# Attention mask and bf16 identity constants: loaded as fp32, staged in two probability buffers, converted on the Vector engine

A Trainium2 kernel in raw Bass, reviewed for correctness before it was run.

## The reference

~~~python
import numpy as np
import jax
import jax.numpy as jnp
def _softmax(x, axis=-1):
    return jax.nn.softmax(x, axis=axis)
def _gelu(x):
    return jax.nn.gelu(x, approximate=True)
def _silu(x):
    return jax.nn.silu(x)
def _sigmoid(x):
    return jax.nn.sigmoid(x)
def _layernorm(x, axis=-1, eps=1e-05):
    m = jnp.mean(x, axis=axis, keepdims=True)
    v = jnp.var(x, axis=axis, keepdims=True)
    return (x - m) / jnp.sqrt(v + eps)
def _scatter_add(tgt, idx, src, axis=0):
    return tgt.at[idx].add(src)
def _segment_sum(src, seg, n):
    return jax.ops.segment_sum(src, seg, n)
kernel_name = 'mk_seq_preln_d1_jaxref_r4_fe9ed5'
def setup_inputs(seed: int=0):
    np.random.seed(seed)
    _w = jnp.asarray
    def _L0_attn_setup():
        import jax, jax.numpy as jnp
        import numpy as np
        MODEL_DIM = 256
        NUM_HEADS = 16
        HEAD_DIM = MODEL_DIM // NUM_HEADS
        WINDOW_SIZE = 64
        BATCH = 1
        SEQ_LEN = 1024
        def local_causal_bias(seq_len, window_size, dtype):
            i = jnp.arange(seq_len)[:, None]
            j = jnp.arange(seq_len)[None, :]
            allowed = (j <= i) & (j > i - window_size)
            neg_inf = jnp.array(-jnp.inf, dtype=dtype)
            return jnp.where(allowed, jnp.array(0.0, dtype=dtype), neg_inf)
        key = jax.random.key(seed)
        k_h, k_q, k_k, k_v, k_o = jax.random.split(key, 5)
        s = 1.0 / np.sqrt(MODEL_DIM)
        hidden = jax.random.normal(k_h, (BATCH, SEQ_LEN, MODEL_DIM), dtype=jnp.float32)
        Wq = jax.random.normal(k_q, (MODEL_DIM, MODEL_DIM), dtype=jnp.float32) * s
        Wk = jax.random.normal(k_k, (MODEL_DIM, MODEL_DIM), dtype=jnp.float32) * s
        Wv = jax.random.normal(k_v, (MODEL_DIM, MODEL_DIM), dtype=jnp.float32) * s
        Wo = jax.random.normal(k_o, (MODEL_DIM, MODEL_DIM), dtype=jnp.float32) * s
        return {'hidden': hidden, 'Wq': Wq, 'Wk': Wk, 'Wv': Wv, 'Wo': Wo}
    _L0_attn_in = _L0_attn_setup()
    def _L0_ffn_setup():
        import jax, jax.numpy as jnp
        import numpy as np
        EPS = 1e-05
        def _quantize(W):
            gamma = jnp.mean(jnp.abs(W))
            return jnp.clip(jnp.round(W / (gamma + EPS)), -1.0, 1.0)
        key = jax.random.key(seed)
        k_x, k_w1, k_b1, k_w2, k_b2 = jax.random.split(key, 5)
        n_embd = 256
        d_ff = 4 * n_embd
        B, S = (4, 1024)
        bound1 = 1.0 / np.sqrt(n_embd)
        bound2 = 1.0 / np.sqrt(d_ff)
        x = jax.random.normal(k_x, (B, S, n_embd), dtype=jnp.float32)
        W1 = jax.random.uniform(k_w1, (d_ff, n_embd), jnp.float32, -bound1, bound1)
        b1 = jax.random.uniform(k_b1, (d_ff,), jnp.float32, -bound1, bound1)
        W2 = jax.random.uniform(k_w2, (n_embd, d_ff), jnp.float32, -bound2, bound2)
        b2 = jax.random.uniform(k_b2, (n_embd,), jnp.float32, -bound2, bound2)
        return {'x': x, 'W1': W1, 'b1': b1, 'W2': W2, 'b2': b2}
    _L0_ffn_in = _L0_ffn_setup()
    _d = {'L0_attn_hidden': _L0_attn_in['hidden'], 'L0_attn_Wq': _L0_attn_in['Wq'], 'L0_attn_Wk': _L0_attn_in['Wk'], 'L0_attn_Wv': _L0_attn_in['Wv'], 'L0_attn_Wo': _L0_attn_in['Wo'], 'L0_ffn_W1': _L0_ffn_in['W1'], 'L0_ffn_b1': _L0_ffn_in['b1'], 'L0_ffn_W2': _L0_ffn_in['W2'], 'L0_ffn_b2': _L0_ffn_in['b2']}
    _x0 = _d['L0_attn_hidden']
    _d['L0_attn_hidden'] = jax.random.normal(jax.random.fold_in(jax.random.key(seed), 1), (4, 2048, 256), dtype=_x0.dtype)
    del _x0
    return _d
def reference(L0_attn_hidden, L0_attn_Wq, L0_attn_Wk, L0_attn_Wv, L0_attn_Wo, L0_ffn_W1, L0_ffn_b1, L0_ffn_W2, L0_ffn_b2):
    def _L0_attn_ref(hidden, Wq, Wk, Wv, Wo):
        import jax, jax.numpy as jnp
        import numpy as np
        MODEL_DIM = 256
        NUM_HEADS = 16
        HEAD_DIM = MODEL_DIM // NUM_HEADS
        WINDOW_SIZE = 64
        BATCH = 1
        SEQ_LEN = 1024
        def local_causal_bias(seq_len, window_size, dtype):
            i = jnp.arange(seq_len)[:, None]
            j = jnp.arange(seq_len)[None, :]
            allowed = (j <= i) & (j > i - window_size)
            neg_inf = jnp.array(-jnp.inf, dtype=dtype)
            return jnp.where(allowed, jnp.array(0.0, dtype=dtype), neg_inf)
        B, S, D = hidden.shape
        def proj(x, W):
            y = jnp.einsum('bsd,ed->bse', x, W)
            return y.reshape(B, S, NUM_HEADS, HEAD_DIM).transpose(0, 2, 1, 3)
        q = proj(hidden, Wq)
        k = proj(hidden, Wk)
        v = proj(hidden, Wv)
        scale = 1.0 / np.sqrt(HEAD_DIM)
        bias = local_causal_bias(S, WINDOW_SIZE, hidden.dtype)
        scores = jnp.einsum('bhqd,bhkd->bhqk', q, k) * scale + bias
        attn = jax.nn.softmax(scores, axis=-1)
        out = jnp.einsum('bhqk,bhkd->bhqd', attn, v)
        out = out.transpose(0, 2, 1, 3).reshape(B, S, D)
        return jnp.einsum('bsd,ed->bse', out, Wo)
    def _L0_ffn_ref(x, W1, b1, W2, b2):
        import jax, jax.numpy as jnp
        import numpy as np
        EPS = 1e-05
        def _quantize(W):
            gamma = jnp.mean(jnp.abs(W))
            return jnp.clip(jnp.round(W / (gamma + EPS)), -1.0, 1.0)
        Wq1 = _quantize(W1)
        Wq2 = _quantize(W2)
        h = jax.nn.relu(jnp.einsum('bsd,fd->bsf', x, Wq1) + b1)
        out = jnp.einsum('bsf,df->bsd', h, Wq2) + b2
        return out
    x = L0_attn_hidden
    x = x + _L0_attn_ref(_layernorm(x, axis=-1), L0_attn_Wq, L0_attn_Wk, L0_attn_Wv, L0_attn_Wo)
    x = x + _L0_ffn_ref(_layernorm(x, axis=-1), L0_ffn_W1, L0_ffn_b1, L0_ffn_W2, L0_ffn_b2)
    return x
_drawn_inputs = setup_inputs
def setup_inputs(seed=0):
    import zlib
    import numpy as np
    out = dict(_drawn_inputs(seed))
    spreads = {}
    factors = {'L0_ffn_b1': 22.137, 'L0_ffn_b2': 64.0}
    for name, (base, spread) in spreads.items():
        noise = np.random.default_rng([zlib.crc32(name.encode()), seed]).standard_normal(out[name].shape)
        drawn = base * np.exp(spread * noise) if base else spread * noise
        out[name] = jnp.asarray(drawn.astype(out[name].dtype))
    for name, factor in factors.items():
        out[name] = (out[name] * factor).astype(out[name].dtype)
    return out
~~~

## The kernel before

This version passed the check below.

~~~python
import concourse.bass as bass
from concourse import mybir
from contextlib import ExitStack
TOK, D, F = 8192, 256, 1024
CH = 512
NCH = TOK // CH
PER_BATCH = 2048 // CH
NQ = NCH * 16
NEG = -1e30
class Queue:
    def __init__(self, sem):
        self.sem, self.ops, self.count, self.seen = sem, [], 0, {}
    def do(self, fn, after=(), signal=True):
        waits = []
        for tok in after:
            if tok is None:
                continue
            sem, value = tok
            if self.seen.get(id(sem), 0) < value:
                self.seen[id(sem)] = value
                waits.append((sem, value))
        if signal:
            self.count += 1
        self.ops.append((waits, fn, (self.sem, 1) if signal else None))
        return (self.sem, self.count) if signal else None
    def dma(self, fn, sem, after=()):
        waits = []
        for tok in after:
            if tok is None:
                continue
            s, value = tok
            if self.seen.get(id(s), 0) < value:
                self.seen[id(s)] = value
                waits.append((s, value))
        self.ops.append((waits, fn, (sem, 16)))
    def wait(self, tok):
        self.ops.append(([tok], None, None))
    def emit(self, eng):
        for waits, fn, inc in self.ops:
            for sem, value in waits:
                eng.wait_ge(sem, value)
            if fn is not None:
                ins = fn(eng)
                if inc is not None:
                    ins.then_inc(inc[0], inc[1])
class Ring:
    def __init__(self, bufs):
        self.bufs, self.n, self.freed = bufs, 0, [()] * len(bufs)
    def take(self):
        i = self.n % len(self.bufs)
        self.n += 1
        return i, self.bufs[i], self.freed[i]
    def free(self, i, *toks):
        self.freed[i] = toks
def build(nc, x_d, wq_d, wk_d, wv_d, wo_d, w1_d, b1_d, w2_d, b2_d, identf_d, identb_d, mask_d, maskf_d, lorow_d, out_d):
    f32, f32r, f16, b16 = mybir.dt.float32, mybir.dt.float32r, mybir.dt.float16, mybir.dt.bfloat16
    ALU, ACT, AX = mybir.AluOpType, mybir.ActivationFunctionType, mybir.AxisListType
    x_t = x_d.rearrange("b s d -> (b s) d").rearrange("(c t p) d -> c p t d", p=128, t=4)
    out_t = out_d.rearrange("b s d -> (b s) d").rearrange("(c t p) d -> c p t d", p=128, t=4)
    with ExitStack() as ctx:
        def sb(name, shape, dt):
            return ctx.enter_context(nc.sbuf_tensor(name, shape, dt))
        def sem(name):
            return ctx.enter_context(nc.semaphore(name))
        PE, DVE, SC, PL, SP = (Queue(sem(n)) for n in ("s_pe", "s_dve", "s_act", "s_pool", "s_sp"))
        identf = sb("identf", [128, 128], f32)
        identb = sb("identb", [128, 128], b16)
        mask = sb("mask", [128, 384], b16)
        maskf = sb("maskf", [128, 384], b16)
        lorow = sb("lorow", [128, 1], f32)
        mhalf = sb("mhalf", [128, 4], f32)
        onesf = sb("onesf", [128, 128], f32)
        ones = sb("ones", [64, 256], f32r)
        wT = {n: [sb(f"w{n}{p}", [128, 2, 512 if n in "qk" else 256], f32r) for p in "hl"] for n in "qkvo"}
        w1T = sb("w1T", [128, 2, F], f32r)
        w2T = sb("w2T", [128, 8, D], f32r)
        b1p = sb("b1p", [64, F], f32r)
        b2p = sb("b2p", [64, D], f32r)
        NX = 4
        xs = [sb(f"x{i}", [128, 4, D], f32) for i in range(NX)]
        xn = {s: sb(f"xn{s}", [128, t, D], f32) for s, t in (("A", 4), ("C", 2))}
        xT = {s: [sb(f"xT{s}{p}", [128, 2, 128 * t], f32r) for p in "hl"] for s, t in (("A", 4), ("C", 2))}
        st = {s: sb(f"st{s}", [128, 4, 6], f32) for s in "AC"}
        mv = {s: sb(f"mv{s}", [128, 4, 2], f32) for s in "AC"}
        ve = {s: sb(f"ve{s}", [128, 4], f32) for s in "AC"}
        rstd = {s: sb(f"rstd{s}", [128, 4], f32) for s in "AC"}
        qtmp = sb("qtmp", [128, CH], f16)
        qs = [sb(f"qs{i}", [128, 4, CH], f16) for i in range(2)]
        qbd = [sb(f"qbd{i}", [128, 16, 4, 32], f16) for i in range(2)]
        kh = [sb(f"kh{i}", [128, 4, 64 + CH], f16) for i in range(2)]
        kl = [sb(f"kl{i}", [128, 4, 64 + CH], f16) for i in range(2)]
        vd = [sb(f"vd{p}", [128, 4, 4, 4, 16], f16) for p in "hl"]
        vb = [sb(f"vb{i}", [128, 18, 4, 2, 4, 16], f16) for i in range(2)]
        pr = Ring([sb(f"p{i}", [128, 384], f32) for i in range(3)])
        pt = Ring([sb(f"pt{i}", [128, 384], f32) for i in range(2)])
        negm = Ring([sb(f"negm{i}", [128, 4], f32) for i in range(4)])
        rsum = Ring([sb(f"rsum{i}", [128, 4], f32) for i in range(4)])
        rden = Ring([sb(f"rden{i}", [128, 4], f32) for i in range(4)])
        th = [sb(f"th{i}", [128, 1600], f16) for i in range(2)]
        tl = [sb(f"tl{i}", [128, 1600], f16) for i in range(2)]
        osum = sb("osum", [128, 2, CH], f32)
        oT = [sb(f"oT{p}", [128, 2, CH], f32r) for p in "hl"]
        hT = [sb(f"hT{p}", [128, 8, CH // 2], f32r) for p in "hl"]
        banks = [ctx.enter_context(nc.psum_tensor(f"ps{i}", [128, 512], f32)) for i in range(8)]
        sring = Ring(banks[0:3])
        pvring = Ring(banks[3:4])
        wring = Ring(banks[4:8])
        s_x = [sem(f"s_x{i}") for i in range(NX)]
        s_c = sem("s_c")
        s_w = {n: sem(f"s_w{n}") for n in "qkvo12"}
        s_b = sem("s_b")
        s_out = sem("s_out")
        nat = {n: xs[2 + i // 2][:, 2 * (i % 2):2 * (i % 2) + 2, :] for i, n in enumerate("qkvo")}
        n1 = vb[0][:, 0:8].rearrange("p a b c d e -> p (a b c d e)").bitcast(f32).rearrange("p (a b) -> p a b", b=256)
        n2 = vb[1][:, 0:8].rearrange("p a b c d e -> p (a b c d e)").bitcast(f32).rearrange("p (a b) -> p a b", b=1024)
        bt = osum[0:64, :, :].rearrange("p a b -> p (a b)")
        bt2 = xn["C"][0:64, 0, :]
        bh = hT[0][0:64, :, :].rearrange("p a b -> p (a b)")
        bl = hT[1][0:64, :, :].rearrange("p a b -> p (a b)")
        x_tok = {}
        def load_x(ch, after=()):
            SP.dma(lambda e: e.dma_start(xs[ch % NX][:, :, :], x_t[ch]), s_x[ch % NX], after)
            x_tok[ch] = (s_x[ch % NX], 16 * (ch // NX + 1))
        def const(dst, src, s):
            SP.dma(lambda e: e.dma_start(dst, src), s)
        t_zero = [PL.do(lambda e: e.memset(bt, 0.0)), PL.do(lambda e: e.memset(bt2, 0.0))]
        load_x(0)
        for d, s in ((identf[:, :], identf_d), (identb[:, :], identb_d), (mask[:, :], mask_d),
                     (maskf[:, :], maskf_d), (lorow[:, :], lorow_d)):
            const(d, s, s_c)
        t_const = (s_c, 16 * 5)
        for n, d in zip("qkvo", (wq_d, wk_d, wv_d, wo_d)):
            const(nat[n], d.rearrange("(t p) d -> p t d", p=128), s_w[n])
        load_x(1)
        const(n1, w1_d.rearrange("(t p) d -> p t d", p=128), s_w["1"])
        const(n2, w2_d.rearrange("(t p) f -> p t f", p=128), s_w["2"])
        for r in (0, 32):
            SP.dma(lambda e, r=r: e.dma_start(bt[r:r + 1, :], b1_d.rearrange("(a n) -> a n", a=1)), s_b, t_zero)
            SP.dma(lambda e, r=r: e.dma_start(bt2[r:r + 1, :], b2_d.rearrange("(a n) -> a n", a=1)), s_b, t_zero)
        t_bias = (s_b, 64)
        t_mhalf = DVE.do(lambda e: e.memset(mhalf[:, :], -0.5))
        t_onesf = DVE.do(lambda e: e.memset(onesf[:, :], 1.0))
        for c in range(2):
            t_ones = DVE.do(lambda e, c=c: e.tensor_copy(ones[:, 128 * c:128 * c + 128], onesf[0:64, :]), [t_onesf])
        t_z = []
        for i in range(2):
            t_z.append(DVE.do(lambda e, i=i: e.memset(qbd[i][:, :, :, :].rearrange("p a b c -> p (a b c)").bitcast(f32), 0.0)))
        t_z.append(DVE.do(lambda e: e.memset(kh[1][:, :, :].rearrange("p a b -> p (a b)").bitcast(f32), 0.0)))
        t_z.append(DVE.do(lambda e: e.memset(kl[1][:, :, :].rearrange("p a b -> p (a b)").bitcast(f32), 0.0)))
        last = {}
        below = xn["A"][:, 0:2, :].rearrange("p a b -> p (a b)")
        def weight(n, scale):
            for t in range(2):
                i, bank, freed = wring.take()
                for c in range(2):
                    tok = PE.do(lambda e, c=c, t=t, bank=bank: e.transpose(
                        bank[:, c * 128:(c + 1) * 128], nat[n][:, c, t * 128:(t + 1) * 128], identf[:, :]),
                        [t_const, (s_w[n], 16), *freed])
                src, hd, ld = bank[:, 0:256], wT[n][0][:, t, :], wT[n][1][:, t, :]
                if n in "qk":
                    src = src.rearrange("p (h d) -> p h d", d=16).unsqueeze(2).to_broadcast([128, 16, 2, 16])
                    hd, ld = (x.rearrange("p (h v d) -> p h v d", v=2, d=16) for x in (hd, ld))
                hi = SC.do(lambda e, src=src, hd=hd: e.activation(hd, src, ACT.Copy, scale=scale), [tok])
                if scale != 1.0:
                    mul = DVE.do(lambda e, t=t, bank=bank: e.tensor_scalar(below[:, 0:256], bank[:, 0:256], scale, None, ALU.mult), [tok, hi, last.get("below")])
                    src = below[:, 0:256].rearrange("p (h d) -> p h d", d=16).unsqueeze(2).to_broadcast([128, 16, 2, 16])
                else:
                    mul = None
                lo = DVE.do(lambda e, src=src, hd=hd, ld=ld: e.tensor_tensor(ld, src, hd.bitcast(f32), ALU.subtract),
                            [tok, hi, mul])
                if mul:
                    last["below"] = lo
                wring.free(i, lo)
            return lo
        t_wt = {}
        for n, s in (("q", 0.25), ("k", 1.0), ("v", 1.0), ("o", 1.0)):
            t_wt[n] = weight(n, s)
        t_nat = t_wt["o"]
        gpart = sb("gpart", [128, 2, 8], f32)
        gsum = sb("gsum", [128, 2], f32)
        thr = sb("thr", [128, 2], f32)
        nthr = sb("nthr", [128, 2], f32)
        t_part = [
            DVE.do(lambda e: e.tensor_reduce(gpart[:, 0, :], n1, AX.X, ALU.add, apply_absolute_value=True), [(s_w["1"], 16)]),
            DVE.do(lambda e: e.tensor_reduce(gpart[:, 1, :], n2.rearrange("p a (b c) -> p (a b) c", c=256), AX.X, ALU.add,
                                             apply_absolute_value=True), [(s_w["2"], 16)])]
        t_gs = DVE.do(lambda e: e.tensor_reduce(gsum[:, :], gpart[:, :, :], AX.X, ALU.add), t_part)
        i, bank, freed = wring.take()
        t_gt = PE.do(lambda e, bank=bank: e.matmul(bank[:, 0:2], onesf[:, 0:128], gsum[:, :], start=True, stop=True),
                     [t_gs, t_onesf, *freed])
        t_thr = DVE.do(lambda e, bank=bank: e.tensor_scalar(thr[:, :], bank[:, 0:2], 1.0 / (D * F), 1e-5, ALU.mult, ALU.add), [t_gt])
        wring.free(i, t_thr)
        t_nthr = DVE.do(lambda e: e.tensor_scalar(nthr[:, :], thr[:, :], -0.5, None, ALU.mult), [t_thr])
        t_thr = DVE.do(lambda e: e.tensor_scalar(thr[:, :], thr[:, :], 0.5, None, ALU.mult), [t_nthr])
        def ternary(dst, col, sources, loaded):
            i, bank, freed = wring.take()
            for c, src in enumerate(sources):
                tok = PE.do(lambda e, c=c, src=src: e.transpose(bank[:, c * 128:(c + 1) * 128], src, identf[:, :]),
                            [t_const, loaded, *freed])
            t_b = DVE.do(lambda e: e.tensor_scalar(below[:, :], bank[:, :], nthr[:, col:col + 1], None, ALU.is_lt), [tok, t_thr, last.get("below")])
            t_q = DVE.do(lambda e: e.scalar_tensor_tensor(out=dst, in0=bank[:, :], scalar=thr[:, col:col + 1],
                                                          in1=below[:, :], op0=ALU.is_gt, op1=ALU.subtract), [t_b])
            wring.free(i, t_q)
            last["below"] = t_q
            return t_q
        for t in range(2):
            for f in range(0, 8, 4):
                t_w1 = ternary(w1T[:, t, f * 128:(f + 4) * 128], 0,
                               [n1[:, f + c, t * 128:(t + 1) * 128] for c in range(4)], (s_w["1"], 16))
        for f in range(0, 8, 2):
            t_w2 = ternary(w2T[:, f:f + 2, :].rearrange("p a b -> p (a b)"), 1,
                           [n2[:, c % 2, (f + c // 2) * 128:(f + c // 2 + 1) * 128] for c in range(4)], (s_w["2"], 16))
        t_bp = []
        for src, dst, n in ((bt, b1p, F), (bt2, b2p, D)):
            t0 = DVE.do(lambda e, dst=dst: e.memset(dst[:, :].bitcast(f32), 0.0))
            t1 = DVE.do(lambda e, src=src, n=n: e.tensor_copy(bh[:, 0:n], src), [t_bias, *t_bp])
            t2 = DVE.do(lambda e, src=src, n=n: e.tensor_tensor(bl[:, 0:n], src, bh[:, 0:n].bitcast(f32), ALU.subtract), [t1])
            DVE.do(lambda e, dst=dst, n=n: e.tensor_copy(dst[0:1, :], bh[0:1, 0:n].bitcast(f32)), [t0, t1])
            t_bp = [DVE.do(lambda e, dst=dst, n=n: e.tensor_copy(dst[32:33, :], bl[32:33, 0:n].bitcast(f32)), [t2])]
        t_z.append(DVE.do(lambda e: e.memset(vb[0][:, :].rearrange("p a b c d e -> p (a b c d e)").bitcast(f32), 0.0), [t_w1, t_part[0]]))
        t_z.append(DVE.do(lambda e: e.memset(vb[1][:, :].rearrange("p a b c d e -> p (a b c d e)").bitcast(f32), 0.0), [t_w2, t_part[1]]))
        t_init = t_z[-1]
        for ch in (2, 3):
            load_x(ch, [t_nat])
        def norm_T(s, src, nt, ready):
            toks = []
            for t in range(nt):
                a = DVE.do(lambda e, t=t: e.bn_stats(st[s][:, t, :], src[:, t, :]), [*ready, last.get("mv" + s)])
                toks.append(a)
            yield
            for t in range(nt):
                b = DVE.do(lambda e, t=t: e.bn_aggr(mv[s][:, t, :], st[s][:, t, :]), [toks[t]])
            c = PL.do(lambda e: e.tensor_scalar(ve[s][:, 0:nt], mv[s][:, 0:nt, 1], 1e-5, None, ALU.add), [b])
            c = PL.do(lambda e: e.tensor_tensor(rstd[s][:, 0:nt], ve[s][:, 0:nt], mhalf[:, 0:nt], ALU.pow), [c, t_mhalf])
            yield
            for t in range(nt):
                d = DVE.do(lambda e, t=t: e.tensor_scalar(
                    xn[s][:, t, :], src[:, t, :], mv[s][:, t, 0:1], rstd[s][:, t:t + 1], ALU.subtract, ALU.mult),
                    [c, last.get("xn" + s), t_bp[0]])
            last["mv" + s] = d
            yield
            kk = 4 // nt
            for k in range(0, 2, kk):
                i, bank, freed = wring.take()
                for j in range(kk):
                    for t in range(nt):
                        at = (j * nt + t) * 128
                        tok = PE.do(lambda e, t=t, kj=k + j, at=at, bank=bank: e.transpose(
                            bank[:, at:at + 128], xn[s][:, t, kj * 128:(kj + 1) * 128], identf[:, :]), [d, *freed])
                hd, ld = (xT[s][p][:, k:k + kk, :].rearrange("p a b -> p (a b)") for p in range(2))
                hi = SC.do(lambda e, hd=hd, bank=bank: e.activation(hd, bank[:, :], ACT.Copy),
                           [tok, last.get("xT" + s), t_bp[0]])
                lo = DVE.do(lambda e, hd=hd, ld=ld, bank=bank: e.tensor_tensor(
                    ld, bank[:, :], hd.bitcast(f32), ALU.subtract), [hi, last.get("xT" + s)])
                wring.free(i, lo)
                yield
            last["xn" + s] = tok
            last["xT" + s + "w"] = lo
        PARTS = ((0, 0), (1, 0), (0, 1))
        ready_q, ready_k, ready_v = {}, {}, {}
        s_last, pv_last, qbd_last = {}, {}, {}
        def stage_a(ch):
            b = ch % 2
            yield from norm_T("A", xs[ch % NX], 4, [x_tok[ch]])
            t_x = last["xTAw"]
            for g in range(4):
                for n in "qk":
                    i, bank, freed = wring.take()
                    m = 0
                    for wp, xp in PARTS:
                        for k in range(2):
                            lhs = wT[n][wp][:, k, 128 * g:128 * g + 128]
                            tok = PE.do(lambda e, lhs=lhs, xp=xp, k=k, m=m, bank=bank: e.matmul(
                                bank[:, :], lhs, xT["A"][xp][:, k, :], start=(m == 0), stop=(m == 5)),
                                [t_x, t_wt[n], *freed])
                            m += 1
                    if n == "q":
                        a = SC.do(lambda e, bank=bank: e.activation(qtmp[:, :], bank[:, :], ACT.Copy, scale=lorow[:, 0:1]),
                                  [tok, last.get("qtmp"), t_const])
                        d = DVE.do(lambda e, g=g, bank=bank: e.tensor_tensor(
                            qs[b][:, g, :], bank[:, :], qtmp[:, :], ALU.subtract), [a, qbd_last.get(ch - 2)])
                        last["qtmp"] = d
                        ready_q[ch, g] = d
                    else:
                        a = SC.do(lambda e, g=g, bank=bank: e.activation(kh[b][:, g, 64:], bank[:, :], ACT.Copy),
                                  [tok, s_last.get(ch - 2), last.get(("kc", ch - 1)), t_init])
                        d = DVE.do(lambda e, g=g, bank=bank: e.tensor_tensor(
                            kl[b][:, g, 64:], bank[:, :], kh[b][:, g, 64:], ALU.subtract), [a, s_last.get(ch - 2)])
                    wring.free(i, d)
                    yield
            for kk in (kh, kl):
                d = DVE.do(lambda e, kk=kk: e.tensor_copy(kk[b][:, :, 0:64], kk[1 - b][:, :, CH:CH + 64]),
                           [d, s_last.get(ch - 2), t_init])
            last["kc", ch] = d
            ready_k[ch] = d
            yield
            for u in range(2):
                i, bank, freed = wring.take()
                for t in range(2):
                    m = 0
                    for wp, xp in PARTS:
                        for k in range(2):
                            tok = PE.do(lambda e, wp=wp, xp=xp, k=k, m=m, t=t, u=u, bank=bank: e.matmul(
                                bank[:, t * 256:(t + 1) * 256],
                                xT["A"][xp][:, k, (2 * u + t) * 128:(2 * u + t + 1) * 128], wT["v"][wp][:, k, :],
                                start=(m == 0), stop=(m == 5)), [t_x, t_wt["v"], *freed])
                            m += 1
                hi_v = vd[0][:, 2 * u:2 * u + 2].rearrange("p t g h d -> p (t g h d)")
                lo_v = vd[1][:, 2 * u:2 * u + 2].rearrange("p t g h d -> p (t g h d)")
                a = SC.do(lambda e, hi_v=hi_v, bank=bank: e.activation(hi_v, bank[:, :], ACT.Copy), [tok, last.get("vd")])
                d = DVE.do(lambda e, hi_v=hi_v, lo_v=lo_v, bank=bank: e.tensor_tensor(lo_v, bank[:, :], hi_v, ALU.subtract),
                           [a, last.get("vd")])
                wring.free(i, d)
                yield
            last["xTA"] = tok
            pa = pv_last.get(ch - 2)
            t_c = DVE.do(lambda e: e.tensor_copy(vb[b][:, 0:2].rearrange("p c g v h d -> p (c g v h d)"),
                                                 vb[1 - b][:, 16:18].rearrange("p c g v h d -> p (c g v h d)")),
                         [pa, t_init, last.get("vs1")])
            last["vc"] = t_c
            n = 0
            for half in range(2):
                for c in range(4):
                    for h in range(4):
                        eng, key = (DVE, "vs0") if n % 2 else (SC, "vs1")
                        dst = vb[b][32 * h:32 * h + 32, 2 + c:18:4, :, half, h, :]
                        src = vd[half][32 * c:32 * c + 32, :, :, h, :]
                        if eng is DVE:
                            tok = DVE.do(lambda e, dst=dst, src=src: e.tensor_copy(dst, src), [d, pa, t_init])
                        else:
                            tok = SC.do(lambda e, dst=dst, src=src: e.activation(dst, src, ACT.Copy), [d, pa, t_init, t_c])
                        last[key] = tok
                        n += 1
                        if n % 8 == 0:
                            yield
            t_j = DVE.do(lambda e: e.memset(gsum[:, 0:1], 0.0), [last["vs1"]])
            last["vd"] = t_j
            ready_v[ch] = t_j
        qb = Ring(qbd)
        q_buf = {}
        def build_q(ch, g):
            i, buf, freed = qb.take()
            q_buf[ch, g] = i
            for h in range(4):
                d = DVE.do(lambda e, h=h: e.tensor_copy(
                    buf[32 * h:32 * h + 32, :, h, :],
                    qs[ch % 2][32 * h:32 * h + 32, g, :].rearrange("p (a b) -> p a b", b=32)),
                    [ready_q[ch, g], t_init, *freed])
            ready_q[ch, g, "bd"] = d
            qbd_last[ch] = d
        quad = {}
        def scores(n):
            ch, g, iq = n // 16, n // 4 % 4, n % 4
            i, bank, freed = sring.take()
            q = quad[n] = {"s": i, "bank": bank}
            first = ch % PER_BATCH == 0 and iq == 0
            buf = qbd[q_buf[ch, g]]
            PE.do(lambda e: e.matmul(bank[:, 0:384], identb[:, :], (maskf if first else mask)[:, :], start=True, stop=False,
                                     skip_group_check=True), [t_const, *freed], signal=False)
            for u in range(4):
                blk = 4 * iq + u
                for m, kk in enumerate((kh, kl)):
                    tok = PE.do(lambda e, u=u, blk=blk, kk=kk, m=m: e.matmul(
                        bank[:, 96 * u:96 * u + 96], buf[:, blk, :, :].rearrange("p h q -> p (h q)"),
                        kk[ch % 2][:, g, 32 * blk:32 * blk + 96], start=False, stop=(m == 1 and u == 3),
                        skip_group_check=True), [ready_q[ch, g, "bd"], ready_k[ch]], signal=(u == 3 and m == 1))
            q["tok"] = tok
            if iq == 3:
                qb.free(q_buf[ch, g], tok)
                s_last[ch] = tok
        def maxes(n):
            q = quad[n]
            i, nm, freed = negm.take()
            q["nm"], q["nmi"] = nm, i
            q["max"] = DVE.do(lambda e: e.tensor_reduce(
                nm[:, :], q["bank"][:, 0:384].rearrange("p (a b) -> p a b", b=96), AX.X, ALU.max, negate=True),
                [q["tok"], *freed])
        def exps(n):
            q = quad[n]
            pi, p, pf = pr.take()
            ri, r, rf = rsum.take()
            q["p"], q["pi"], q["r"], q["ri"] = p, pi, r, ri
            for u in range(4):
                tok = SC.do(lambda e, u=u: e.activation(
                    p[:, 96 * u:96 * u + 96], q["bank"][:, 96 * u:96 * u + 96], ACT.Exp, bias=q["nm"][:, u:u + 1],
                    accum_out=r[:, u:u + 1]), [q["max"], *pf, *rf], signal=(u == 3))
            q["exp"] = tok
            sring.free(q["s"], tok)
            negm.free(q["nmi"], tok)
        def normalise(n):
            q = quad[n]
            i, rd, freed = rden.take()
            a = DVE.do(lambda e: e.reciprocal(rd[:, :], q["r"][:, :]), [q["exp"], *freed])
            rsum.free(q["ri"], a)
            p3 = q["p"][:, :].rearrange("p (a b) -> p a b", b=96)
            q["norm"] = PL.do(lambda e: e.tensor_tensor(
                p3, p3, rd[:, :].unsqueeze(2).to_broadcast([128, 4, 96]), ALU.mult), [a])
            rden.free(i, q["norm"])
        def transposes(n):
            q = quad[n]
            i, t, freed = pt.take()
            q["t"], q["ti"] = t, i
            q["tr"] = DVE.do(lambda e: e.transpose(t[:, :], q["p"][:, :]), [q["norm"], *freed])
            pr.free(q["pi"], q["tr"])
        def split(n):
            q = quad[n]
            g, iq = n // 4, n % 4
            hi, lo = (x[g % 2][:, 384 * iq:384 * iq + 384] for x in (th, tl))
            a = SC.do(lambda e: e.activation(hi, q["t"][:, :], ACT.Copy), [q["tr"], last.get(("pv", g - 2))])
            q["lo"] = PL.do(lambda e: e.tensor_tensor(lo, q["t"][:, :], hi, ALU.subtract), [a, last.get(("pv", g - 2))])
            pt.free(q["ti"], q["lo"])
        def values(n):
            ch, g, gg = n // 16, n // 4 % 4, n // 4
            i, bank, freed = pvring.take()
            vbuf = vb[ch % 2]
            first = True
            for c in range(-2, 16):
                i0, i1 = max(c, 0), min(c + 3, 16)
                off, k = 64 * i0 + 32 * c + 64, i1 - i0
                lhs = vbuf[:, c + 2, g].rearrange("p v h d -> p (v h d)")
                for tt in (th, tl):
                    rhs = tt[gg % 2][:, off:off + 64 * k].rearrange("p (a b) -> p a b", b=64)[:, :, 0:32]
                    tok = PE.do(lambda e, lhs=lhs, rhs=rhs, i0=i0, i1=i1, first=first, c=c: e.matmul(
                        bank[:, 32 * i0:32 * i1], lhs, rhs, start=first, stop=(c == 15), skip_group_check=True),
                        [quad[n]["lo"], ready_v[ch], *freed])
                    first = False
            last["pv", gg] = tok
            pv_last[ch] = tok
            base = 64 * (g % 2)
            dst = osum[base:base + 64, g // 2, :]
            a = SC.do(lambda e: e.activation(dst, bank[64:128, :], ACT.Copy), [tok, last.get("osum"), t_bp[0]])
            d = DVE.do(lambda e: e.tensor_tensor(dst, bank[0:64, :], dst, ALU.add), [a])
            pvring.free(i, d)
            if g % 2:
                t = g // 2
                hi = SC.do(lambda e: e.activation(oT[0][:, t, :], osum[:, t, :], ACT.Copy), [d, last.get("oT")])
                lo = DVE.do(lambda e: e.tensor_tensor(oT[1][:, t, :], osum[:, t, :], oT[0][:, t, :].bitcast(f32), ALU.subtract),
                            [hi, last.get("oT")])
                last["osum_next"] = lo
                last["oTw", ch] = lo
                if t == 1:
                    last["osum"] = lo
            for m in range(n - 3, n + 1):
                del quad[m]
        def stage_c(ch):
            x = xs[ch % NX]
            for u in range(2):
                x2 = x[:, 2 * u:2 * u + 2, :].rearrange("p a b -> p (a b)")
                i, bank, freed = wring.take()
                for t in range(2):
                    m = 0
                    for wp, xp in PARTS:
                        for k in range(2):
                            tok = PE.do(lambda e, wp=wp, xp=xp, k=k, m=m, t=t, u=u, bank=bank: e.matmul(
                                bank[:, t * 256:(t + 1) * 256],
                                oT[xp][:, k, (2 * u + t) * 128:(2 * u + t + 1) * 128], wT["o"][wp][:, k, :],
                                start=(m == 0), stop=(m == 5)), [last["oTw", ch], t_wt["o"], *freed])
                            m += 1
                last["oT"] = tok
                d = DVE.do(lambda e, x2=x2, bank=bank: e.tensor_tensor(x2, bank[:, :], x2, ALU.add), [tok, last["mvA"]])
                wring.free(i, d)
                yield
                yield from norm_T("C", x[:, 2 * u:2 * u + 2, :], 2, [d])
                t_x = last["xTCw"]
                for f in range(0, 8, 2):
                    i, bank, freed = wring.take()
                    for j in range(2):
                        ff, o = slice((f + j) * 128, (f + j + 1) * 128), slice(j * 256, j * 256 + 256)
                        PE.do(lambda e, ff=ff, o=o, bank=bank: e.matmul(bank[:, o], b1p[:, ff], ones[:, 0:256],
                                                                        start=True, stop=False),
                              [t_bp[0], t_ones, *freed], signal=False)
                        for xp in range(2):
                            for k in range(2):
                                tok = PE.do(lambda e, ff=ff, o=o, xp=xp, k=k, bank=bank: e.matmul(
                                    bank[:, o], w1T[:, k, ff], xT["C"][xp][:, k, :],
                                    start=False, stop=(xp + k == 2)), [t_x, t_w1])
                    hd, ld = (hT[p][:, f:f + 2, :].rearrange("p a b -> p (a b)") for p in range(2))
                    a = SC.do(lambda e, hd=hd, bank=bank: e.activation(hd, bank[:, :], ACT.Relu), [tok, last.get("hT"), t_bp[0]])
                    d = DVE.do(lambda e, hd=hd, ld=ld, bank=bank: e.scalar_tensor_tensor(
                        out=ld, in0=bank[:, :], scalar=0.0, in1=hd.bitcast(f32),
                        op0=ALU.max, op1=ALU.subtract), [a, last.get("hT")])
                    wring.free(i, d)
                    yield
                last["xTC"] = tok
                t_h = d
                i, bank, freed = wring.take()
                for t in range(2):
                    o = slice(t * 256, (t + 1) * 256)
                    PE.do(lambda e, o=o, bank=bank: e.matmul(bank[:, o], ones[:, 0:128], b2p[:, :], start=True, stop=False),
                          [t_bp[0], t_ones, *freed], signal=False)
                    for f in range(8):
                        for hp in range(2):
                            tok = PE.do(lambda e, t=t, o=o, f=f, hp=hp, bank=bank: e.matmul(
                                bank[:, o], hT[hp][:, f, t * 128:(t + 1) * 128], w2T[:, f, :],
                                start=False, stop=(f == 7 and hp == 1)), [t_h, t_w2])
                    if t == 0:
                        yield
                last["hT"] = tok
                d = DVE.do(lambda e, x2=x2, bank=bank: e.tensor_tensor(x2, bank[:, :], x2, ALU.add), [tok])
                wring.free(i, d)
                yield
            SP.dma(lambda e: e.dma_start(out_t[ch], x[:, :, :]), s_out, [d])
            if ch + NX < NCH:
                load_x(ch + NX, [(s_out, 16 * (ch + 1))])
        for _ in stage_a(0):
            pass
        build_q(0, 0)
        a_gen, c_gens = None, []
        n = 0
        while n < NQ or c_gens or n < NQ + 12:
            ch, k = n // 16, n % 16
            if k == 0 and ch + 1 < NCH:
                a_gen = stage_a(ch + 1)
            if n < NQ:
                scores(n)
                maxes(n)
                exps(n)
            if 0 <= n - 1 < NQ:
                normalise(n - 1)
            if 0 <= n - 2 < NQ:
                transposes(n - 2)
            if 0 <= n - 3 < NQ:
                split(n - 3)
            if 0 <= n - 4 < NQ and (n - 4) % 4 == 3:
                values(n - 4)
                if (n - 4) % 16 == 15:
                    c_gens.append(stage_c((n - 4) // 16))
            for _ in range(2):
                if a_gen is not None and next(a_gen, 0) == 0:
                    a_gen = None
            for _ in range(2):
                if c_gens and next(c_gens[0], 0) == 0:
                    c_gens.pop(0)
            if n % 4 == 1 and n // 4 + 1 < NQ // 4:
                if k == 13:
                    while a_gen is not None and next(a_gen, 0) != 0:
                        pass
                    a_gen = None
                build_q((n // 4 + 1) // 4, (n // 4 + 1) % 4)
            n += 1
        SP.wait((s_out, 16 * NCH))
        block = ctx.enter_context(nc.Block())
        @block.sync
        def _(eng):
            SP.emit(eng)
        @block.gpsimd
        def _(eng):
            PL.emit(eng)
        @block.scalar
        def _(eng):
            SC.emit(eng)
        @block.vector
        def _(eng):
            DVE.emit(eng)
        @block.tensor
        def _(eng):
            PE.emit(eng)
_INS = ["L0_attn_hidden", "L0_attn_Wq", "L0_attn_Wk", "L0_attn_Wv", "L0_attn_Wo",
        "L0_ffn_W1", "L0_ffn_b1", "L0_ffn_W2", "L0_ffn_b2"]
def _constants():
    import ml_dtypes
    import numpy as np
    q = np.arange(128)[:, None, None] % 32
    u = np.arange(4)[None, :, None]
    k = np.arange(96)[None, None, :]
    seen = (k <= q + 64) & (k > q) & (u >= 0)
    inside = 32 * u - 64 + k >= 0
    mask = np.where(seen, 0.0, NEG).astype(ml_dtypes.bfloat16).reshape(128, 384)
    maskf = np.where(seen & inside, 0.0, NEG).astype(ml_dtypes.bfloat16).reshape(128, 384)
    lorow = ((np.arange(128) % 32) >= 16).astype(np.float32)[:, None]
    return {"identf": np.eye(128, dtype=np.float32), "identb": np.eye(128).astype(ml_dtypes.bfloat16),
            "mask": mask, "maskf": maskf, "lorow": lorow}
def kernel(**inputs):
    import numpy as np
    import concourse.bacc as bacc
    from concourse.bass_utils import run_bass_kernel_spmd
    nc = bacc.Bacc("TRN2", target_bir_lowering=False, num_devices=1)
    arrays, args = {}, []
    for name, a in [(n, inputs[n]) for n in _INS] + list(_constants().items()):
        a = np.ascontiguousarray(a)
        arrays[f"in_{name}"] = a
        args.append(nc.dram_tensor(f"in_{name}", a.shape, mybir.dt.from_np(a.dtype), kind="ExternalInput").ap())
    out = nc.dram_tensor("out", (4, 2048, 256), mybir.dt.float32, kind="ExternalOutput").ap()
    build(nc, *args, out)
    r = run_bass_kernel_spmd(nc, [arrays], core_ids=[0])
    return r.results[0]["out"]
~~~

## The change

The kernel should no longer need bfloat16 arrays from the host. The two attention masks arrive as fp32 and are staged in the first two buffers of the `pr` ring, which are idle during set-up. The Vector engine then casts them to the bf16 tiles `mask` and `maskf`, and makes `identb` from `identf`. The score matmuls wait on the last of these casts, and the two staging buffers return to their ring with that cast as the release token.

~~~diff
--- before.py
+++ after.py
@@ -51,9 +51,9 @@
         self.n += 1
         return i, self.bufs[i], self.freed[i]
     def free(self, i, *toks):
         self.freed[i] = toks
-def build(nc, x_d, wq_d, wk_d, wv_d, wo_d, w1_d, b1_d, w2_d, b2_d, identf_d, identb_d, mask_d, maskf_d, lorow_d, out_d):
+def build(nc, x_d, wq_d, wk_d, wv_d, wo_d, w1_d, b1_d, w2_d, b2_d, identf_d, mask_d, maskf_d, lorow_d, out_d):
     f32, f32r, f16, b16 = mybir.dt.float32, mybir.dt.float32r, mybir.dt.float16, mybir.dt.bfloat16
     ALU, ACT, AX = mybir.AluOpType, mybir.ActivationFunctionType, mybir.AxisListType
     x_t = x_d.rearrange("b s d -> (b s) d").rearrange("(c t p) d -> c p t d", p=128, t=4)
     out_t = out_d.rearrange("b s d -> (b s) d").rearrange("(c t p) d -> c p t d", p=128, t=4)
@@ -124,12 +124,11 @@
         def const(dst, src, s):
             SP.dma(lambda e: e.dma_start(dst, src), s)
         t_zero = [PL.do(lambda e: e.memset(bt, 0.0)), PL.do(lambda e: e.memset(bt2, 0.0))]
         load_x(0)
-        for d, s in ((identf[:, :], identf_d), (identb[:, :], identb_d), (mask[:, :], mask_d),
-                     (maskf[:, :], maskf_d), (lorow[:, :], lorow_d)):
+        for d, s in ((identf[:, :], identf_d), (pr.bufs[0][:, :], mask_d), (pr.bufs[1][:, :], maskf_d), (lorow[:, :], lorow_d)):
             const(d, s, s_c)
-        t_const = (s_c, 16 * 5)
+        t_const = (s_c, 16 * 4)
         for n, d in zip("qkvo", (wq_d, wk_d, wv_d, wo_d)):
             const(nat[n], d.rearrange("(t p) d -> p t d", p=128), s_w[n])
         load_x(1)
         const(n1, w1_d.rearrange("(t p) d -> p t d", p=128), s_w["1"])
@@ -141,8 +140,13 @@
         t_mhalf = DVE.do(lambda e: e.memset(mhalf[:, :], -0.5))
         t_onesf = DVE.do(lambda e: e.memset(onesf[:, :], 1.0))
         for c in range(2):
             t_ones = DVE.do(lambda e, c=c: e.tensor_copy(ones[:, 128 * c:128 * c + 128], onesf[0:64, :]), [t_onesf])
+        DVE.do(lambda e: e.tensor_copy(identb[:, :], identf[:, :]), [t_const])
+        DVE.do(lambda e: e.tensor_copy(mask[:, :], pr.bufs[0][:, :]))
+        t_mask = DVE.do(lambda e: e.tensor_copy(maskf[:, :], pr.bufs[1][:, :]))
+        for i in range(2):
+            pr.free(i, t_mask)
         t_z = []
         for i in range(2):
             t_z.append(DVE.do(lambda e, i=i: e.memset(qbd[i][:, :, :, :].rearrange("p a b c -> p (a b c)").bitcast(f32), 0.0)))
         t_z.append(DVE.do(lambda e: e.memset(kh[1][:, :, :].rearrange("p a b -> p (a b)").bitcast(f32), 0.0)))
@@ -355,9 +359,9 @@
             q = quad[n] = {"s": i, "bank": bank}
             first = ch % PER_BATCH == 0 and iq == 0
             buf = qbd[q_buf[ch, g]]
             PE.do(lambda e: e.matmul(bank[:, 0:384], identb[:, :], (maskf if first else mask)[:, :], start=True, stop=False,
-                                     skip_group_check=True), [t_const, *freed], signal=False)
+                                     skip_group_check=True), [t_mask, *freed], signal=False)
             for u in range(4):
                 blk = 4 * iq + u
                 for m, kk in enumerate((kh, kl)):
                     tok = PE.do(lambda e, u=u, blk=blk, kk=kk, m=m: e.matmul(
@@ -557,20 +561,18 @@
             PE.emit(eng)
 _INS = ["L0_attn_hidden", "L0_attn_Wq", "L0_attn_Wk", "L0_attn_Wv", "L0_attn_Wo",
         "L0_ffn_W1", "L0_ffn_b1", "L0_ffn_W2", "L0_ffn_b2"]
 def _constants():
-    import ml_dtypes
     import numpy as np
     q = np.arange(128)[:, None, None] % 32
     u = np.arange(4)[None, :, None]
     k = np.arange(96)[None, None, :]
     seen = (k <= q + 64) & (k > q) & (u >= 0)
     inside = 32 * u - 64 + k >= 0
-    mask = np.where(seen, 0.0, NEG).astype(ml_dtypes.bfloat16).reshape(128, 384)
-    maskf = np.where(seen & inside, 0.0, NEG).astype(ml_dtypes.bfloat16).reshape(128, 384)
+    mask = np.where(seen, 0.0, NEG).astype(np.float32).reshape(128, 384)
+    maskf = np.where(seen & inside, 0.0, NEG).astype(np.float32).reshape(128, 384)
     lorow = ((np.arange(128) % 32) >= 16).astype(np.float32)[:, None]
-    return {"identf": np.eye(128, dtype=np.float32), "identb": np.eye(128).astype(ml_dtypes.bfloat16),
-            "mask": mask, "maskf": maskf, "lorow": lorow}
+    return {"identf": np.eye(128, dtype=np.float32), "mask": mask, "maskf": maskf, "lorow": lorow}
 def kernel(**inputs):
     import numpy as np
     import concourse.bacc as bacc
     from concourse.bass_utils import run_bass_kernel_spmd
~~~

## The check

The check is the build for the chip, then a run in the instruction-level simulator with its race detector on. The run must end, and the outputs must be finite and agree with the reference within bounds. The ways it can end:

A. it passes
B. a data race: two accesses to the same memory (SBUF, PSUM or DRAM) that nothing orders, a PSUM bank conflict among them
C. a semaphore race: a wait that different increments can meet, or an increment or clear that is not ordered with a wait and can change what the wait sees
D. deadlock or hang: instructions wait on each other for ever, whether the build finds the cycle, the simulator stops, or the run times out
E. NaN or inf turns up in an output or on the way
F. wrong values: finite, but they differ from the reference by more than the check allows
G. a read of memory that was never written or still holds another tile's data, or an access out of bounds
H. the build refuses the kernel: no space, an operand or instruction that the hardware rules do not allow, or a check of the builder such as low-precision accumulation
I. the chip stops the program with an error

## The review, before the run

**Count on `s_c`.** The loop now issues four DMAs: `identf`, the two staged masks and `lorow`. Each adds 16, so the semaphore ends at 64, and `t_const = (s_c, 16 * 4)` waits for exactly that. No other DMA uses `s_c`, and 64 can only be reached when all four have fully landed. A leftover 80 would have hung the kernel, but none remains: every user takes `t_const`.

**Staging buffers `pr.bufs[0]` and `pr.bufs[1]`.** The DMA is their first writer. The readers are the two mask copies on DVE. These carry no wait of their own, but the copy to `identb` just before them carries `[t_const]`. The wait is emitted in DVE's single in-order stream, so both copies come after the data.

The next writer is `exps` on ScalarE, at quads 0 and 1. `pr.free(i, t_mask)` fills `freed[0]` and `freed[1]`, and `exps` takes them as `*pf`. If `seen` drops that wait, ScalarE has already waited for a later `s_dve` value. `q["max"]` is also a later DVE token. Buffer 2 is never staged and keeps its empty tuple. Quads 3 and 4 see the normal `q["tr"]` release.

**`identb`, `mask`, `maskf`.** DVE is the only writer. The first score matmul is the only reader, and it now waits on `t_mask`, the last of the three copies. All three copies signal and DVE completes in order, so that count covers all of them. The edge lost from `t_const` costs nothing: PE waited for it at the weight transposes, and `t_mask` implies it. DVE reading `identf` while PE transposes with it is read against read.

**Deadlock.** The new DVE wait sits near the head of its queue. The four constant DMAs stand on SP behind only `load_x(0)`, and none of them has an `after`. SP first blocks later, on `t_zero` from GpSimd, which does not need DVE. No cycle arises. Three more increments of `s_dve` shift all later tokens alike, because `count` is taken when each operation is queued.

**Late binding.** The new lambdas look up `mask`, `maskf`, `identb`, `identf` and `pr` at emission. None of these names is bound again in `build`, and `pr.bufs` keeps its list. `const(dst, src, s)` captures its arguments by call. The new loop over `i` does not disturb an older lambda, since those that use `i` bind it as a default. `t_mask` is visible to the nested `scores`.

**Arguments and shapes.** The dictionary order is `identf, mask, maskf, lorow`, and the signature of `build` has the same order with `identb_d` gone. Both masks are [128, 384] fp32 into [128, 384] fp32 tiles, so the SP DMA casts nothing. This matters because the Trainium skill's page "DMA: Bandwidth & Descriptors" restricts a casting DMA to the GpSimd queue. Nothing else in `_constants` needs `ml_dtypes`.

**Operand rules and space.** The copies are ordinary SBUF-to-SBUF fp32-to-bf16 `tensor_copy` with one input. No tile was added or enlarged. No PSUM bank changes hands.

**Numerics and initialisation.** Zero and one are exact in bf16. `NEG = -1e30` is well inside bf16's range and stays finite. Any small rounding difference in it vanishes under the exponential. Identity times mask still yields finite sums. Every element of the three bf16 tiles is written before use.

**Least trust.** The place that deserves it is the reuse of `pr.bufs` as a landing area, where a missing release would let an early exponential overwrite a mask. The `pr.free` loop closes it, and the same queue order protects the two copies without explicit waits.

Chances: A 96%, B 1%, C 0.5%, D 0.5%, E 0.3%, F 0.5%, G 0.4%, H 0.6%, I 0.2%.

Forecast: A.

## The result

The version passed the check.

## Why

The change replaces three DMA-filled bf16 tiles with tiles written by the Vector engine. Four places could have broken.

**The count on `s_c`.** Four DMAs (`identf`, the two staged masks, `lorow`) add 16 each, and `t_const = (s_c, 16 * 4)` waits for 64, which needs all four in full. A leftover `16 * 5` would have made DVE wait for 80 at the `identb` copy, and PE at its first weight transpose. SP has no fifth DMA for `s_c`, so neither wait could end (not run).

**From the DMAs to the casts.** The wait that carries this is on one line: `DVE.do(lambda e: e.tensor_copy(identb[:, :], identf[:, :]), [t_const])`. The four DVE operations before it never wait for a DMA. The two mask copies have no wait of their own. They stand behind this one in the same queue, and `emit` writes the wait ahead of all three. Without `[t_const]`, or with a mask copy placed ahead of that line, DVE would read the staging buffers with nothing to order it after the DMA (not run).

**From the casts to the score matmuls.** DVE signals after every operation: `t_mhalf` is 1, `t_onesf` 2, the `ones` copies 3 and 4, `identb` 5, `mask` 6, `maskf` 7. So `t_mask` is `s_dve` at 7. The four `t_z` memsets that follow take 8 to 11. The first `weight` call then makes `mul` 12 and `lo` 13, and `wring.free(i, lo)` stores 13 on the first work bank. `wring` has four banks, and the eight `weight` banks go round twice. The fifth take, the first one for `v`, therefore makes PE wait for 13.

After that, `seen` drops the wait for 7 in `scores`. The named token is right, but an earlier and larger wait does the work. Leaving `t_const` there would have been covered the same way, though only by that accident of order.

**Reuse of the staging buffers.** `exps` writes `pr.bufs[0]` and `pr.bufs[1]` at quads 0 and 1. Its list begins with `q["max"]`, a DVE token far above 7, so the token stored by `pr.free(i, t_mask)` is dropped as already met. Both casts lie before that maximum in DVE's queue, so the order holds. `free` does not touch `n`, so `take` still starts at buffer 0.

**Values.** The masks are [128, 384] fp32 on both sides of the DMA, which casts nothing. The order `identf`, `mask`, `maskf`, `lorow` in the dictionary matches the signature of `build`. Zero and one are exact in bf16. `NEG` stays finite and far below any score. Each row keeps its own position (`k = q + 64`) in both masks, so the row maximum is an ordinary score and masked entries vanish in the exponential.

**What is not settled.** One passing run shows that the whole met this check. It does not show which waits are necessary; that comes from counting in the code. How the cast rounds -1e30 is not shown, and the outputs do not depend on it.

## On a chip

The pass leaves open the bits that the chip's fp32-to-bf16 cast gives for -1e30; nothing shown settles them, and by the code any finite value of that size serves. Sharing `s_c` among four DMAs in flight should hold on a chip because the wait is for the full total, which rests on the Trainium skill's page "DMA: Bandwidth & Descriptors".

## The review in hindsight

The forecast was right. The deciding steps were the count of four DMAs to 64 and the remark that the mask copies inherit the `t_const` wait of the `identb` copy through DVE's in-order stream.

There is one real flaw, in the closing paragraph: "a missing release would let an early exponential overwrite a mask. The `pr.free` loop closes it". The review had itself noted that `q["max"]` is "also a later DVE token". That token comes first in the list in `exps`, so the stored release never becomes a wait, and leaving it out would have changed nothing in the emitted program.

In the same way, the score matmul "now waits on `t_mask`" only in name. The token is 7, and PE has waited for `s_dve` at 13 since the fifth work bank. The line that deserved least trust was the single `[t_const]` on the `identb` copy, since no earlier wait on DVE stands in for it.

## What to carry to other kernels

When a constant goes from a direct load to a load followed by a cast, recount the DMA semaphore, then find the wait that orders each cast after its load. Where a helper drops waits already met, work out with numbers which waits are emitted, because a token in the list may do nothing and an unrelated earlier wait may carry the order. Where several DMAs share one semaphore, check that the wait is for the full total of all the DMAs on it that can be in flight; a smaller value does not tell which one has landed.
